# A change to a kernel

A Trainium2 kernel in raw Bass. Each change is traced through the code before it is run; then its result is given, and at the end why.

## The inputs

The reference program's inputs, by name, type and shape:

~~~text
L0_attn_x: float32 [4, 1024, 256]
L0_attn_Wq: float32 [256, 256]
L0_attn_bq: float32 [256]
L0_attn_Wk: float32 [256, 256]
L0_attn_bk: float32 [256]
L0_attn_Wv: float32 [256, 256]
L0_attn_bv: float32 [256]
L0_attn_Wo: float32 [256, 256]
L0_attn_bo: float32 [256]
L0_ffn_w_gate: float32 [8, 256]
L0_ffn_W1: float32 [8, 256, 1024]
L0_ffn_b1: float32 [8, 1024]
L0_ffn_W2: float32 [8, 1024, 256]
L0_ffn_b2: float32 [8, 256]
L1_attn_h_filter: float32 [4, 256]
L1_attn_g_filter: float32 [4, 256]
L1_attn_h_synth: float32 [4, 256]
L1_attn_g_synth: float32 [4, 256]
L1_attn_norm_gamma: float32 [256]
L1_attn_norm_beta: float32 [256]
L1_ffn_gate_w: float32 [8, 256]
L1_ffn_w1: float32 [8, 256, 256]
L1_ffn_b1: float32 [8, 256]
L1_ffn_w2: float32 [8, 256, 256]
L1_ffn_b2: float32 [8, 256]
~~~

## The kernel

This version passes the check below. Parts that the changes do not touch are left out, as marked.

~~~python
from contextlib import ExitStack
import concourse.bass as bass
from concourse import mybir
FP32 = mybir.dt.float32
BF16 = mybir.dt.bfloat16
I32 = mybir.dt.int32
ALU = mybir.AluOpType
ACT = mybir.ActivationFunctionType
AX = mybir.AxisListType
P = 128
B, S, D = 4, 1024, 256
N = B * S
H, HD = 16, 16
KC = D // P
NT = N // P
TB = S // P
E = 8
NH = B * H
L1, L2 = S // 2, S // 4
HALF = 512
# ... lines 21 to 25 left out
SLOTS = 4
# ... lines 27 to 31 left out
        for sem in self.sems:
            self.nc.gpsimd.sem_clear(sem)
    @staticmethod
    def label(name):
        n = Mem.uses[name] = Mem.uses.get(name, -1) + 1
        return f"{name}_{n}" if n else name
    def sb(self, name, shape, dt=FP32):
        return self.stack.enter_context(self.nc.sbuf_tensor(self.label(name), shape, dt))
    def ps(self, name, shape=(P, HALF), dt=FP32):
        return self.stack.enter_context(self.nc.psum_tensor(self.label(name), list(shape), dt))
    def sem(self, name):
        self.sems.append(self.stack.enter_context(self.nc.semaphore(self.label(name))))
        return self.sems[-1]
def wait_from(eng, sem, value):
    if not isinstance(value, int) or value > 0:
        eng.wait_ge(sem, value)
def wait_apart(eng, spare, sem, value):
    if not isinstance(value, int) or value > 0:
        eng.wait_ge(sem, value)
        eng.sem_inc(spare, 1)
# ... lines 52 to 58 left out
def peeled_ends(eng, count, body):
    body(0, True, False)
    with eng.Fori(1, count - 1) as i:
        body(i, False, False)
    body(count - 1, False, True)
def stage_constants(nc, mem, c):
    c.ident = mem.sb("ident", [P, P])
# ... lines 66 to 83 left out
def stage_project(nc, a, c):
    CH = HALF
    with ExitStack() as stack:
        mem = Mem(nc, stack)
        w = mem.sb("w_qkv", [P, KC, 3 * D])
        bias = mem.sb("b_qk", [P, 2, KC])
        bv = mem.sb("bv_all", [P, D])
        xt = [mem.sb(f"xt{u}", [P, KC, CH]) for u in range(2)]
# ... lines 92 to 102 left out
        spare_p = mem.sem("a_spare")
# ... lines 104 to 160 left out
            def _(pool):
                def second(b):
                    for u in range(2):
                        for m in range(4):
                            wait_apart(pool, spare_p, rest_ready, b * 8 + 4 * u + m + 1)
                            nc.gpsimd.tensor_copy(part[m][:, 1, :], rest[m % 2][:, :]).then_inc(part2_ready, 1)
                peeled(pool, B, second)
# ... lines 168 to 195 left out
def stage_attention(nc, a, c):
    KT = TB
    with ExitStack() as stack:
        mem = Mem(nc, stack)
# ... lines 200 to 215 left out
        spare_p = mem.sem("b_spare")
# ... lines 217 to 253 left out
        with nc.Block() as block:
# ... lines 255 to 305 left out
                def body(g, first, last):
                    for u in range(SLOTS):
                        n = g * SLOTS + u
                        wait_apart(pool, spare_p, pv_done, (n - 1) * 4)
                        nc.gpsimd.tensor_copy(vpad[u % 2][:, :, 0:HD], c.v[:, bass.ds(n, 1), :, :]
                                              .rearrange("p h t r -> p (h t) r")).then_inc(v_copied, 1)
                        if not (last and u >= 2):
                            negate(n + 2, u)
# ... lines 314 to 397 left out
            def _(act):
# ... lines 399 to 402 left out
                def body(g, first, last):
# ... lines 404 to 416 left out
            def _(dve):
# ... lines 418 to 449 left out
                def body(g, first, last):
                    for u in range(SLOTS):
                        n = g * SLOTS + u
                        before = count_before(g, first, last, u)
# ... lines 454 to 469 left out
        self.eng, self.sem, self.count = eng, sem, 0
# ... lines 471 to 476 left out
def stage_output(nc, a, c, w2, w2_loaded):
    PAIRS, HB = TB // 2, TB // 2
    with ExitStack() as stack:
        mem = Mem(nc, stack)
# ... lines 481 to 483 left out
        at = [mem.sb(f"c_attn{u}", [P, 2, D]) for u in range(2)]
        ot = [mem.sb(f"c_attn_t{u}", [P, 2, KC, P]) for u in range(2)]
        p_tr = [mem.ps(f"c_ps_t{u}") for u in range(2)]
        p_y = [mem.ps(f"c_ps_y{u}") for u in range(2)]
# ... lines 488 to 491 left out
        summed, spare, spare_p = mem.sem("c_summed"), mem.sem("c_spare"), mem.sem("c_spare_pool")
        ao = c.ao.rearrange("p (b h) t r -> p b h t r", b=B)
        FC = w2.shape[1] // E
        w2_experts = a.w2_0.rearrange("e (f p) d -> e p f d", p=P)
        tokens = a.x.rearrange("(b h t p) d -> b h p t d", b=B, h=2, p=P)
        with nc.Block() as block:
# ... lines 498 to 510 left out
            def _(pool):
                def add_bias(b):
                    for h in range(2):
                        wait_apart(pool, spare_p, loaded_x[h], b * 16 + 16)
                        nc.gpsimd.tensor_tensor(xin[h][:, :, :], xin[h][:, :, :],
                                                bcast(bo[:, :].unsqueeze(1), [P, HB, D]), ALU.add)\
                            .then_inc(bias_added, 1)
                pool.wait_ge(loaded_b, 16)
                peeled(pool, B, add_bias)
# ... lines 520 to 547 left out
            def _(act):
# ... lines 549 to 553 left out
                def copies(b, first, last):
                    for s in range(PAIRS):
# ... lines 556 to 559 left out
                        nc.scalar.activation(ot[s % 2][:, :, :, :].rearrange("p j c n -> p (j c n)"),
                                             p_tr[s % 2][:, :], ACT.Copy).then_inc(copied, 1)
# ... lines 562 to 580 left out
def stage_load_stats(nc, c, src):
    HB, HALVES = TB // 2, B * 2
    with ExitStack() as stack:
        mem = Mem(nc, stack)
        loaded = [mem.sem(f"l_loaded{h}") for h in range(HALVES)]
        rows = src.rearrange("(i p) d -> p i d", p=P)
        with nc.Block() as block:
            @block.sync
            def _(sp):
                for h in range(HALVES):
                    sp.dma_start(c.y[:, h * HB:(h + 1) * HB, :], rows[:, h * HB:(h + 1) * HB, :])\
                        .then_inc(loaded[h], 16)
            @block.vector
            def _(dve):
                for h in range(HALVES):
                    dve.wait_ge(loaded[h], 16)
                    for i in range(h * HB, (h + 1) * HB):
                        row_stats(nc, c, i)
# ... lines 599 to 601 left out
        mem = Mem(nc, stack)
# ... lines 603 to 628 left out
            def _(act):
                act.wait_ge(var_ready, 1)
                nc.scalar.activation(root[:, :], var[:, :], ACT.Sqrt).then_inc(root_ready, 1)
# ... lines 632 to 635 left out
def stage_gate(nc, c, wgate, rows):
    PAIRS, HB = TB // 2, TB // 2
    with ExitStack() as stack:
        mem = Mem(nc, stack)
        wg = mem.sb("g_w", [P, KC, E])
        st = [mem.sb(f"g_rows{u}", [P, HB, D]) for u in range(2)]
        xt = [mem.sb(f"g_rows_t{u}", [P, 2, KC, P]) for u in range(2)]
# ... lines 643 to 651 left out
        halves = rows.rearrange("(b h t p) d -> b h p t d", b=B, h=2, p=P)
        with nc.Block() as block:
# ... lines 654 to 712 left out
            def _(act):
                def copy_logits(i, s):
                    act.wait_ge(gated, i + 1)
                    wait_from(act, logits_turned, i - 1)
                    nc.scalar.activation(lt[s % 2][:, :, :].rearrange("e j n -> e (j n)"), p_lt[s % 2][0:E, 0:2 * P],
                                         ACT.Copy).then_inc(lt_copied, 1)
                def copy(b, first, last):
                    for s in range(PAIRS):
                        act.wait_ge(turned, b * PAIRS + s + 1)
                        wait_from(act, gated, b * PAIRS + s - 1)
                        nc.scalar.activation(xt[s % 2][:, :, :, :].rearrange("p j c n -> p (j c n)"),
                                             p_tr[s % 2][:, :], ACT.Copy).then_inc(copied, 1)
# ... lines 725 to 729 left out
def stage_route(nc, c, tiles, fixed, rows, sums, late_loads=None, wide=1):
    with ExitStack() as stack:
        mem = Mem(nc, stack)
# ... lines 733 to 765 left out
        with nc.Block() as block:
            @block.sync
            def _(sp):
                for b in range(B):
                    sp.dma_start(sums[b * S:(b + 1) * S, :], rows[b * S:(b + 1) * S, :]).then_inc(sums_copied, 16)
                sp.wait_ge(sums_copied, 16 * B)
# ... lines 772 to 786 left out
            def _(act):
                act.wait_ge(shifted, 1)
                nc.scalar.activation(t["ex"][:, :, :], t["ex"][:, :, :], ACT.Exp).then_inc(ex_done, 1)
                if late_loads is not None:
                    late_loads(act)
            @block.vector
            def _(dve):
# ... lines 794 to 814 left out
                link(v.tensor_reduce(small["w1"][:, :], t["pr"][:, :, :], axis=AX.X, op=ALU.max))
# ... lines 816 to 818 left out
                link(v.tensor_reduce(small["w2"][:, :], t["pr2"][:, :, :], axis=AX.X, op=ALU.max))
# ... lines 820 to 858 left out
                link(v.tensor_copy(c.owner[:, 0:owners], ownf[:, :]))
                for k, gain in enumerate((small["w1"], small["w2"])):
                    link(v.tensor_copy(value[:, k, :, 0], token[:, :]))
                    link(v.tensor_copy(value[:, k, :, 1], gain[:, :]))
                def outer_products(g, first, last):
                    for u in range(DEEP):
# ... lines 865 to 867 left out
                        v.scalar_tensor_tensor(
                            out=oh_hi[u][:, :, :], in0=bcast(iota_t[:, :].unsqueeze(1), [P, 2, tiles]),
                            scalar=hi[:, k, bass.ds(i, 1)],
                            in1=bcast(value[:, k, bass.ds(i, 1), :].rearrange("p i a -> p (i a)").unsqueeze(2),
                                      [P, 2, tiles]),
                            op0=ALU.is_equal, op1=ALU.mult).then_inc(hi_done, 1)
                peeled_ends(dve, 2 * NT // DEEP, outer_products)
                dve.wait_ge(mapped, 2 * NT)
                link(v.tensor_copy(table[:, :, :].rearrange("p a t -> p (a t)"), p_m[:, 0:2 * tiles]))
                link(v.tensor_scalar(c.scatter[:, 0:tiles], table[:, 0, :], float(N), None, ALU.add))
                link(v.tensor_scalar(c.gather[:, 0:tiles], table[:, 0, :], float(N), float(N - 1), ALU.add, ALU.min))
                link(v.tensor_copy(c.gains[:, 0:tiles], table[:, 1, :]))
            @block.tensor
            def _(pe):
                pe.wait_ge(mask_done, 1)
                pe.wait_ge(made, 7)
                nc.tensor.matmul(p_r[:, 0:G], tri[:, :], maskb[:, :], start=True, stop=True)
                nc.tensor.matmul(p_n[:, 0:G], ones[:, :], maskb[:, :], start=True, stop=True).then_inc(ranked, 1)
                def outer_products(g, first, last):
                    for u in range(DEEP):
                        pe.wait_ge(hi_done, g * DEEP + u + 1)
                        nc.tensor.matmul(p_m[:, 0:2 * tiles], oh_lo[u][:, :],
                                         oh_hi[u][:, :, :].rearrange("p a t -> p (a t)"),
# ... lines 891 to 1092 stand in the diff
    BANKS = FC // 2
    with ExitStack() as stack:
        mem = Mem(nc, stack)
        ig = [[mem.sb(f"m_ig{u}{j}", [P, 1], I32) for j in range(2)] for u in range(2)]
        isc = [[mem.sb(f"m_is{u}{j}", [P, 1], I32) for j in range(2)] for u in range(2)]
        w1s = [mem.sb(f"m_w1{u}", [P, KC * F + FC]) for u in range(2)]
        xg = [mem.sb(f"m_x{u}", [P, 2, D]) for u in range(2)]
        xt = [mem.sb(f"m_xt{u}", [P, KC, T]) for u in range(2)]
        ht = [mem.sb(f"m_ht{u}", [P, FC, T]) for u in range(2)]
        ys = [mem.sb(f"m_y{u}", [P, 2, D]) for u in range(2)]
        p_x = mem.ps("m_ps_x")
        p_h = [mem.ps(f"m_ps_h{n}") for n in range(BANKS)]
        p_y = [mem.ps(f"m_ps_y{j}") for j in range(2)]
        idx_g, idx_s = mem.sem("m_idx_g"), mem.sem("m_idx_s")
        w1_loaded = [mem.sem(f"m_w1_loaded{u}") for u in range(2)]
        gathered = [mem.sem(f"m_gathered{u}") for u in range(2)]
        added = [mem.sem(f"m_added{u}") for u in range(2)]
        x_turned, x_copied = mem.sem("m_x_turned"), mem.sem("m_x_copied")
        h_made, act_done = mem.sem("m_h_made"), mem.sem("m_act_done")
        y_made, y_biased, y_scaled = mem.sem("m_y_made"), mem.sem("m_y_biased"), mem.sem("m_y_scaled")
        spare_p, spare_sp = mem.sem("m_spare"), mem.sem("m_spare_sp")
        assert tiles % 2 == 1
        def sequence(eng, tile):
            tile(0, 0, 0, False)
            with eng.Fori(0, (tiles - 3) // 2) as g:
                for u in (1, 0):
                    tile(g * 2 + 2 - u, u, g + 1 - u, False)
            tile(tiles - 2, 1, (tiles - 3) // 2, False)
            tile(tiles - 1, 0, (tiles - 1) // 2, True)
        with nc.Block() as block:
            @block.sync
            def _(sp):
                owner = sp.alloc_register(Mem.label("owner_sp"))
                def tile(t, u, n, last):
                    wait_apart(sp, spare_sp, act_done, t * FC - FC)
                    sp.reg_load(owner, c.owner[0:1, bass.ds(t, 1)])
                    e = sp.snap(owner, min_val=0, max_val=E - 1)
                    sp.dma_start(w1s[u][:, :], w1[bass.ds(e, 1), :, :].rearrange("e p f -> (e p) f"))\
                        .then_inc(w1_loaded[u], 16)
                sequence(sp, tile)
            @block.gpsimd
            def _(pool):
                def gather(t, u):
                    for j in range(2):
                        wait_apart(pool, spare_p, idx_g, t * 2 + j + 1)
                        pool.indirect_dma_start(out=xg[u][:, j, :], out_offset=None, in_=rows,
                                                in_offset=bass.IndirectOffsetOnAxis(ap=ig[u][j][:, :], axis=0))\
                            .then_inc(gathered[u], 16)
                def add(t, u, n):
                    wait_apart(pool, spare_p, added[1 - u], n * 32 + u * 32)
                    for j in range(2):
                        wait_apart(pool, spare_p, idx_s, t * 2 + j + 1)
                        wait_apart(pool, spare_p, y_scaled, t * 2 + j + 1)
                        pool.indirect_dma_start(out=sums, out_offset=bass.IndirectOffsetOnAxis(ap=isc[u][j][:, :], axis=0),
                                                in_=ys[u][:, j, :], in_offset=None, bounds_check=N - 1,
                                                oob_is_err=False, compute_op=ALU.add).then_inc(added[u], 16)
# ... lines 1149 to 1155 left out
                pool.wait_ge(added[0], (tiles + 1) // 2 * 32)
                pool.wait_ge(added[1], tiles // 2 * 32)
            @block.tensor
            def _(pe):
                owner = pe.alloc_register(Mem.label("owner_pe"))
                def turn_x(t, u, n):
                    pe.wait_ge(gathered[u], n * 32 + 32)
                    wait_from(pe, x_copied, t)
                    for k in range(KC):
                        for j in range(2):
                            at = k * T + j * P
                            mm = nc.tensor.transpose(p_x[:, at:at + P], xg[u][:, j, k * P:(k + 1) * P], c.ident[:, :])
                    mm.then_inc(x_turned, 1)
                def first_product(t, u, n):
                    pe.wait_ge(x_copied, t + 1)
                    pe.wait_ge(w1_loaded[u], n * 16 + 16)
                    for f in range(FC):
                        if f % 2 == 0:
                            wait_from(pe, act_done, t * FC - FC + f + 2)
# ... lines 1175 to 1178 left out
                        if f % 2 == 1:
                            mm.then_inc(h_made, 1)
                def second_product(t, u, e):
                    for j in range(2):
                        wait_from(pe, y_biased, t * 2 - 1 + j)
                        for f in range(FC):
                            if j == 0:
                                pe.wait_ge(act_done, t * FC + f + 1)
# ... lines 1187 to 1189 left out
                        mm.then_inc(y_made, 1)
# ... lines 1191 to 1199 left out
            def _(act):
                def tile(t, u, n, last):
                    for f in range(FC):
                        if f % 2 == 0:
                            act.wait_ge(h_made, t * BANKS + f // 2 + 1)
                        nc.scalar.activation(ht[u][:, f, :], p_h[f // 2][:, f % 2 * T:(f % 2 + 1) * T], func,
                                             bias=w1s[u][:, KC * F + f:KC * F + f + 1]).then_inc(act_done, 1)
                    for j in range(2):
                        act.wait_ge(y_biased, t * 2 + j + 1)
                        nc.scalar.activation(ys[u][:, j, :], ys[u][:, j, :], ACT.Copy,
                                             scale=c.gains[:, bass.ds(t * 2 + j, 1)]).then_inc(y_scaled, 1)
                sequence(act, tile)
            @block.vector
            def _(dve):
                owner = dve.alloc_register(Mem.label("owner_dve"))
                def gather_indices(t, u):
                    for j in range(2):
                        nc.vector.tensor_copy(ig[u][j][:, :], c.gather[:, bass.ds(t * 2 + j, 1)]).then_inc(idx_g, 1)
                def copy_x(t, u):
                    dve.wait_ge(x_turned, t + 1)
                    nc.vector.tensor_copy(xt[u][:, :, :].rearrange("p c n -> p (c n)"), p_x[:, :]).then_inc(x_copied, 1)
                def tile(t, u, n, last):
# ... lines 1222 to 1227 left out
                    wait_from(dve, added[u], n * 32)
                    for j in range(2):
                        nc.vector.tensor_copy(isc[u][j][:, :], c.scatter[:, bass.ds(t * 2 + j, 1)]).then_inc(idx_s, 1)
                        dve.wait_ge(y_made, t * 2 + j + 1)
                        nc.vector.tensor_tensor(ys[u][:, j, :], p_y[j][:, 0:D],
                                                b2[:, bass.ds(e, 1), :].rearrange("p a d -> p (a d)"),
                                                ALU.add).then_inc(y_biased, 1)
# ... lines 1235 to 1239 left out
def stage_to_channels(nc, c):
    with ExitStack() as stack:
        mem = Mem(nc, stack)
# ... lines 1243 to 1245 left out
        with nc.Block() as block:
            @block.vector
            def _(dve):
                nc.vector.memset(c.xe[:, :, :, L1:L1 + 2], 0.0)
                nc.vector.memset(c.xo[:, :, :, 0:1], 0.0)
                with dve.Fori(0, B) as b:
                    for t in range(TB):
                        normalised(nc, c, c.x2[:, bass.ds(b * TB + t, 1), :].rearrange("p a d -> p (a d)"),
                                   b * TB + t).then_inc(ready, 1)
# ... lines 1255 to 1267 left out
            def _(act):
                with act.Fori(0, B) as b:
                    for s, pair in enumerate(PAIRS):
                        act.wait_ge(turned, b * len(PAIRS) + s + 1)
                        dst, at = (c.xe, 0) if s % 2 == 0 else (c.xo, 1)
                        at += (pair[0] // 2) * P
                        nc.scalar.activation(
                            dst[:, :, bass.ds(b, 1), at:at + 2 * P].rearrange("p c b n -> p (c b) n"),
                            p_tr[s][:, :].rearrange("p (c n) -> p c n", c=KC), ACT.Copy).then_inc(copied, 1)
        mem.clear()
def stage_wavelet(nc, a, c):
    with ExitStack() as stack:
        mem = Mem(nc, stack)
# ... lines 1281 to 1298 left out
        loaded, order, made = mem.sem("w_loaded"), mem.sem("w_order"), mem.sem("w_made")
# ... lines 1300 to 1317 left out
        def part(x, at, n, step=1):
            return lambda k: x[:, k, :, at:at + (n - 1) * step + 1:step]
        def of_batch(x, b, at, n, step=1):
            return lambda k: x[:, k, b, at:at + (n - 1) * step + 1:step]
        with nc.Block() as block:
            @block.sync
            def _(sp):
                sp.dma_start(fil[:, :, :, :], a.filters).then_inc(loaded, 16)
# ... lines 1326 to 1336 left out
            def _(dve):
# ... lines 1338 to 1343 left out
                dve.wait_ge(loaded, 16)
# ... lines 1345 to 1429 left out
                def tiles(b):
# ... lines 1431 to 1446 left out
            def _(act):
                def first_tap(dst, src, scalar, sem):
                    nc.scalar.activation(dst, src, ACT.Copy, scale=scalar).then_inc(sem, 1)
                def diagonals(n, count, scalar):
                    for k in range(KC):
                        for j in range(count):
                            last = nc.scalar.activation(diag[:, k, n + j, :], c.ident[:, :], ACT.Copy,
                                                        scale=scalar(j)(k))
# ... lines 1455 to 1474 left out
                act.wait_ge(loaded, 16)
# ... lines 1476 to 1490 left out
                for b in range(B):
                    act.wait_ge(turned, 2 * b + 2)
                    nc.scalar.activation(htt[:, b, :, :, :].rearrange("p c j n -> p (c j n)"),
                                         banks[2 * b + 1][:, :], ACT.Copy).then_inc(ht_copied, 1)
# ... lines 1495 to 1577 left out
def stage_affine(nc, a, c, weight_loads):
    HB = TB // 2
    with ExitStack() as stack:
        mem = Mem(nc, stack)
        gamma = mem.sb("n_gamma", [P, D])
        beta = mem.sb("n_beta", [P, D])
        loaded, moved, scaled = mem.sem("n_loaded"), mem.sem("n_moved"), mem.sem("n_scaled")
        summed, spare = mem.sem("n_summed"), mem.sem("n_spare")
        loaded_b = mem.sem("n_loaded_beta")
        with nc.Block() as block:
            @block.sync
            def _(sp):
                sp.dma_start(beta[:, :], a.beta.partition_broadcast(P)).then_inc(loaded_b, 16)
                sp.dma_start(gamma[:, :], a.gamma.partition_broadcast(P)).then_inc(loaded, 16)
            @block.scalar
            def _(act):
                weight_loads(act)
            @block.gpsimd
            def _(pool):
                pool.wait_ge(loaded_b, 16)
                with pool.Fori(0, B * 2) as h:
                    part = c.x2[:, bass.ds(h * HB, HB), :]
                    nc.gpsimd.tensor_tensor(part, part, bcast(beta[:, :].unsqueeze(1), [P, HB, D]), ALU.add)\
                        .then_inc(moved, 1)
            @block.vector
            def _(dve):
                def flat(x, i):
                    return x[:, bass.ds(i, 1), :].rearrange("p a d -> p (a d)")
                def scale(i):
                    nc.vector.scalar_tensor_tensor(out=flat(c.y, i), in0=flat(c.y, i), scalar=c.mean[:, bass.ds(i, 1)],
                                                   in1=gamma[:, :], op0=ALU.subtract, op1=ALU.mult).then_inc(scaled, 1)
                def add(i):
                    dve.wait_ge(scaled, i + 1)
                    nc.vector.scalar_tensor_tensor(out=flat(c.y, i), in0=flat(c.y, i), scalar=c.rstd[:, bass.ds(i, 1)],
                                                   in1=flat(c.x2, i), op0=ALU.mult, op1=ALU.add).then_inc(summed, 1)
# ... lines 1613 to 1615 left out
                dve.wait_ge(loaded, 16)
# ... lines 1617 to 1627 left out
def stage_store(nc, c, out):
    HB, HALVES, BUFS = TB // 2, B * 2, 4
    with ExitStack() as stack:
        mem = Mem(nc, stack)
        st = [mem.sb(f"s_rows{u}", [P, HB, D]) for u in range(BUFS)]
        ready = mem.sem("s_ready")
        stored = [mem.sem(f"s_stored{u}") for u in range(BUFS)]
        rows = out.rearrange("(i p) d -> p i d", p=P)
        with nc.Block() as block:
            @block.vector
            def _(dve):
                for h in range(HALVES):
                    wait_from(dve, stored[h % BUFS], 16 * (h // BUFS))
                    for t in range(HB):
                        last = normalised(nc, c, st[h % BUFS][:, t, :], h * HB + t)
                    last.then_inc(ready, 1)
            @block.sync
            def _(sp):
                for h in range(HALVES):
                    sp.wait_ge(ready, h + 1)
                    sp.dma_start(rows[:, h * HB:(h + 1) * HB, :], st[h % BUFS][:, :, :]).then_inc(stored[h % BUFS], 16)
                for u in range(BUFS):
                    sp.wait_ge(stored[u], 16 * (HALVES // BUFS))
class Names:
    pass
def build(nc, a, out):
    Mem.uses = {}
# ... lines 1655 to 1658 left out
    rows = [dram(f"rows{n}", [N, D]) for n in range(2)]
    sums = [dram(f"sums{n}", [N, D]) for n in range(2)]
# ... lines 1661 to 1664 left out
    CAP = int(1.25 * N / E) // P
    with ExitStack() as stack:
        mem = Mem(nc, stack)
# ... lines 1668 to 1673 left out
        c.gather = mem.sb("gather", [P, most], I32)
        c.scatter = mem.sb("scatter", [P, most], I32)
        c.gains = mem.sb("gains", [P, most])
        c.owner = mem.sb("owner", [P, most], I32)
        with ExitStack() as inner:
            m = Mem(nc, inner)
            w2 = m.sb("w2", [P, E * (F0 // P), D])
# ... lines 1681 to 1683 left out
            half = E * (F0 // P) * D // 2
# ... lines 1685 to 1690 left out
            FC = F0 // P
            stage_output(nc, a, c, w2, w2_loaded)
            stage_rstd(nc, c)
            b2 = late[:, E * F0:E * (F0 + D)].rearrange("p (e d) -> p e d", e=E)
            stage_gate(nc, c, a.gate_0, rows[0])
            def late_loads(act):
                act.dma_start(b2, a.b2_0.partition_broadcast(P)).then_inc(b_loaded, 16)
                for e in range(E // 2, E):
                    act.dma_start(w2[:, e * FC:(e + 1) * FC, :], a.w2_0[e].rearrange("(f p) d -> p f d", p=P))\
                        .then_inc(w2_loaded, 16)
            stage_route(nc, c, most, None, rows[0], sums[0], late_loads, WIDE)
            with nc.Block() as block:
                @block.tensor
                def _(pe):
                    pe.wait_ge(w2_loaded, 16 * E)
                @block.vector
                def _(dve):
                    dve.wait_ge(b_loaded, 16)
            stage_experts_wide(nc, c, units, F0, a.w1_0, w2, b2, ACT.Gelu, rows[0], sums[0])
            m.clear()
        with ExitStack() as inner:
            m = Mem(nc, inner)
            c.y = m.sb("y", [P, NT, D])
            c.x2 = m.sb("x2", [P, NT, D])
            with ExitStack() as inner2:
                m2 = Mem(nc, inner2)
                c.xe = m2.sb("x_even", [P, KC, B, L1 + 2])
                c.xo = m2.sb("x_odd", [P, KC, B, L1 + 2])
                stage_load_stats(nc, c, sums[0])
                stage_rstd(nc, c)
                stage_to_channels(nc, c)
                stage_wavelet(nc, a, c)
# ... lines 1723 to 1735 stand in the diff
            stage_gate(nc, c, a.gate_1, rows[1])
            stage_route(nc, c, CAP * E, CAP, rows[1], sums[1])
            with nc.Block() as block:
# ... lines 1739 to 1748 stand in the diff
def kernel(**inputs):
    import numpy as np
    import concourse.bacc as bacc
    from concourse.bass_utils import run_bass_kernel_spmd
    g = {k: np.asarray(v) for k, v in inputs.items()}
    J = S // (2 * P)
    x = g["L0_attn_x"].reshape(B, J, P, 2, D).transpose(0, 1, 3, 2, 4).reshape(N, D)
    taps = np.stack([g["L1_attn_" + n] for n in ("h_filter", "g_filter", "h_synth", "g_synth")])
    arrays = {
        "x": x, "xt": x.T,
        "wqkv": np.concatenate([g["L0_attn_W" + n].T for n in "qkv"], axis=1),
        "bqk": np.stack([g["L0_attn_b" + n].reshape(KC, P) for n in "qk"]).transpose(2, 0, 1),
        "bv": g["L0_attn_bv"], "wo": g["L0_attn_Wo"].T, "bo": g["L0_attn_bo"],
        "gate_0": g["L0_ffn_w_gate"].T,
        "w1_0": np.concatenate([
            g["L0_ffn_W1"].reshape(E, KC, P, 4 * D).transpose(0, 2, 1, 3).reshape(E, P, KC * 4 * D),
            g["L0_ffn_b1"].reshape(E, 4 * D // P, P).transpose(0, 2, 1)], axis=2),
# ... lines 1766 to 1772 stand in the diff
    a = Names()
    feed = {}
    for name, array in arrays.items():
        feed["in_" + name] = np.ascontiguousarray(array)
        handle = nc.dram_tensor("in_" + name, array.shape, mybir.dt.from_np(array.dtype), kind="ExternalInput")
        a.__dict__[name] = handle.ap()
    out = nc.dram_tensor("out_rows", [N, D], FP32, kind="ExternalOutput").ap()
    build(nc, a, out)
    r = run_bass_kernel_spmd(nc, [feed], core_ids=[0])
    rows = r.results[0]["out_rows"]
    return rows.reshape(B, J, 2, P, D).transpose(0, 1, 3, 2, 4).reshape(B, S, D)
~~~

## The check

Each version is built for the chip and then run in the instruction-level simulator with its race detector on. The run must end, and the outputs must be finite and agree with the reference within bounds. A version can fail by a data race, a semaphore race, a deadlock, NaN or inf, wrong values, a read of memory that it has not written, or a refusal by the build. The simulator fills memory that was never written with NaN and refuses most reads of bytes that still belong to an earlier tile. The race detector takes semaphore waits and drains, with what follows from them, as order. Queue order serves between TensorE's matmuls and transposes, except in the row-tile case below; on another engine it does not order a compute instruction's write after an earlier compute instruction's read, whatever the distance. It also counts as data races, when nothing orders them, two engines on one PSUM bank and 32-partition quadrant, reads included; two matmuls from different row tiles of one tiling mode into one bank and quadrant; and two Pool instructions in which different Q7 cores both read or both write the same 16 partitions, the cores being counted from each operand's start partition. A wait on an engine's compute instruction covers its earlier compute instructions. Most reads of SBUF or PSUM bytes last written under another tensor's name are refused, padding included.

## Change 1, to the kernel above

~~~diff
--- before.py
+++ after.py
@@ -891,202 +891,150 @@
                                          start=(first and u == 0), stop=(last and u == DEEP - 1)).then_inc(mapped, 1)
                 peeled_ends(pe, 2 * NT // DEEP, outer_products)
         mem.clear()
-def stage_experts(nc, c, tiles, fixed, F, w1, w2, b1, b2, func, rows, sums):
-    FC = F // P
-    HW = min(F, HALF)
-    STEP, AHEAD = (2, 2) if fixed is None else (2 * fixed, fixed)
+def stage_experts_columns(nc, c, per, w1, w2, b1, b2, func, rows, sums, finish=None):
+    FC, T = D // P, per * P
+    TH = T // 2
+    BANKS = (per + 1) // 2
     with ExitStack() as stack:
         mem = Mem(nc, stack)
-        ig = [mem.sb(f"m_ig{u}", [P, 1], I32) for u in range(AHEAD)]
-        isc = [mem.sb(f"m_is{u}", [P, 1], I32) for u in range(2)]
-        xg = [mem.sb(f"m_x{u}", [P, D]) for u in range(AHEAD)]
-        xt = [mem.sb(f"m_xt{u}", [P, KC, P]) for u in range(2)]
-        hs = [mem.sb(f"m_h{u}", [P, F]) for u in range(2)]
-        ht = [mem.sb(f"m_ht{u}", [P, FC, P]) for u in range(2)]
-        ys = [mem.sb(f"m_y{u}", [P, D]) for u in range(2)]
-        p_x, p_y = mem.ps("m_ps_x"), mem.ps("m_ps_y")
-        BUFS = 2 if F <= HALF else 1
-        p_hs = [mem.ps(f"m_ps_h{u}", (P, max(F, HALF))) for u in range(BUFS)]
-        p_t = mem.ps("m_ps_t", (P, max(F, HALF)))
+        ig = [mem.sb(f"m_ig{j}", [P, 1], I32) for j in range(2 * per)]
+        isc = [mem.sb(f"m_is{j}", [P, 1], I32) for j in range(2 * per)]
+        xg = [mem.sb(f"m_x{u}", [P, per, D]) for u in range(2)]
+        xt = [mem.sb(f"m_xt{u}", [P, KC, T]) for u in range(2)]
+        ht = [mem.sb(f"m_ht{u}", [P, FC, T]) for u in range(2)]
+        ys = [mem.sb(f"m_y{u}", [P, per, D]) for u in range(2)]
+        p_x = [mem.ps(f"m_ps_x{n}") for n in range(BANKS)]
+        p_h = [mem.ps(f"m_ps_h{f}") for f in range(FC)]
+        p_y = [mem.ps(f"m_ps_y{n}") for n in range(2)]
         idx_g, idx_s = mem.sem("m_idx_g"), mem.sem("m_idx_s")
-        gathered = [mem.sem(f"m_gathered{u}") for u in range(AHEAD)]
-        added = [mem.sem(f"m_added{u}") for u in range(2)]
+        gathered = [[mem.sem(f"m_gathered{u}{n}") for n in range(BANKS)] for u in range(2)]
+        added = mem.sem("m_added")
         x_turned, x_copied = mem.sem("m_x_turned"), mem.sem("m_x_copied")
-        h_made, biased, act_done = mem.sem("m_h_made"), mem.sem("m_biased"), mem.sem("m_act_done")
-        h_turned, h_copied = mem.sem("m_h_turned"), mem.sem("m_h_copied")
+        h_made, act_done = mem.sem("m_h_made"), mem.sem("m_act_done")
         y_made, y_biased, y_scaled = mem.sem("m_y_made"), mem.sem("m_y_biased"), mem.sem("m_y_scaled")
-        spare_p = mem.sem("m_spare")
-        halves = F // HW
+        def chunks(n):
+            return range(2 * n, min(2 * n + 2, per))
+        def bank_of(half):
+            return (0, 1) if half == 0 else (2,)
         with nc.Block() as block:
-            def steps(eng, body):
-                peeled_ends(eng, tiles // STEP, body)
             @block.gpsimd
             def _(pool):
-                def gather(t, u):
-                    wait_apart(pool, spare_p, idx_g, t + 1)
-                    pool.indirect_dma_start(out=xg[u][:, :], out_offset=None, in_=rows,
-                                            in_offset=bass.IndirectOffsetOnAxis(ap=ig[u][:, :], axis=0))\
-                        .then_inc(gathered[u], 16)
-                def add(t, u):
-                    wait_apart(pool, spare_p, idx_s, t + 1)
-                    wait_apart(pool, spare_p, y_scaled, t + 1)
-                    pool.indirect_dma_start(out=sums, out_offset=bass.IndirectOffsetOnAxis(ap=isc[u][:, :], axis=0),
-                                            in_=ys[u][:, :], in_offset=None, bounds_check=N - 1, oob_is_err=False,
-                                            compute_op=ALU.add).then_inc(added[u], 16)
-                for u in range(AHEAD):
-                    gather(u, u)
-                def body(g, first, last):
-                    t = g * STEP
-                    for u in range(STEP):
-                        if not (last and u >= STEP - AHEAD):
-                            gather(t + u + AHEAD, u % AHEAD)
-                        if first and u == 0:
-                            continue
-                        before = [t * 8 + (u // 2) * 16, t * 8 + ((u - 1) // 2) * 16]
-                        if fixed is None:
-                            wait_apart(pool, spare_p, added[u % 2], before[u % 2])
-                        elif u - 1 in (0, fixed):
-                            wait_apart(pool, spare_p, added[0], before[0])
-                            wait_apart(pool, spare_p, added[1], before[1])
-                        add(t + u - 1, (u - 1) % 2)
-                steps(pool, body)
-                if fixed is None:
-                    pool.wait_ge(added[0], 8 * tiles)
-                add(tiles - 1, 1)
-                for u in range(2):
-                    pool.wait_ge(added[u], 8 * tiles)
+                def gather(e):
+                    for j in range(per):
+                        pool.wait_ge(idx_g, e * per + j + 1)
+                        pool.indirect_dma_start(out=xg[e % 2][:, j, :], out_offset=None, in_=rows,
+                                                in_offset=bass.IndirectOffsetOnAxis(ap=ig[e % 2 * per + j][:, :], axis=0))\
+                            .then_inc(gathered[e % 2][j // 2], 16)
+                def add(e):
+                    wait_from(pool, added, e * per * 16)
+                    for j in range(per):
+                        pool.wait_ge(idx_s, e * per + j + 1)
+                        pool.wait_ge(y_scaled, e * per + j + 1)
+                        pool.indirect_dma_start(out=sums,
+                                                out_offset=bass.IndirectOffsetOnAxis(ap=isc[e % 2 * per + j][:, :], axis=0),
+                                                in_=ys[e % 2][:, j, :], in_offset=None, bounds_check=N - 1,
+                                                oob_is_err=False, compute_op=ALU.add).then_inc(added, 16)
+                gather(0)
+                for e in range(E):
+                    if e + 1 < E:
+                        gather(e + 1)
+                    add(e)
+                if finish is None:
+                    pool.wait_ge(added, E * per * 16)
+            if finish is not None:
+                @block.sync
+                def _(sp):
+                    sp.wait_ge(added, E * per * 16)
+                    finish.loads_and_stores(sp)
             @block.tensor
             def _(pe):
-                def turn_x(g, u):
-                    t, a = g * STEP + u, u % AHEAD
-                    pe.wait_ge(gathered[a], g * (STEP // AHEAD * 16) + (u // AHEAD * 16 + 16))
-                    wait_from(pe, x_copied, t)
+                def turn_x(e, n):
+                    pe.wait_ge(gathered[e % 2][n], (e // 2 + 1) * len(chunks(n)) * 16)
+                    wait_from(pe, x_copied, (e - 1) * BANKS + n + 1)
                     for k in range(KC):
-                        mm = nc.tensor.transpose(p_x[:, k * P:(k + 1) * P], xg[a][:, k * P:(k + 1) * P], c.ident[:, :])
+                        for j in chunks(n):
+                            at = (k * 2 + j % 2) * P
+                            mm = nc.tensor.transpose(p_x[n][:, at:at + P], xg[e % 2][:, j, k * P:(k + 1) * P],
+                                                     c.ident[:, :])
                     mm.then_inc(x_turned, 1)
-                owner = [pe.alloc_register(Mem.label("owner_pe")) for u in range(2)]
-                def load_owner(t, u):
-                    if fixed is None:
-                        pe.reg_load(owner[u], c.owner[0:1, bass.ds(t, 1)])
-                def expert(g, u):
-                    if fixed is None:
-                        return pe.snap(owner[u % 2], min_val=0, max_val=E - 1)
-                    return g * 2 + u // fixed
-                def first_product(t, u, e):
-                    pe.wait_ge(x_copied, t + 1)
-                    for half in range(halves):
-                        wait_from(pe, biased, t * halves + (half - BUFS * halves + 1))
+                def first_product(e, half):
+                    pe.wait_ge(x_copied, e * BANKS + bank_of(half)[-1] + 1)
+                    for f in range(FC):
+                        wait_from(pe, act_done, (2 * e + half - 1) * FC + f + 1)
                         for k in range(KC):
-                            mm = nc.tensor.matmul(p_hs[u % BUFS][:, half * HW:(half + 1) * HW], xt[u][:, k, :],
-                                                  w1[:, bass.ds(e * KC + k, 1), half * HW:(half + 1) * HW]
-                                                  .rearrange("p a f -> p (a f)"),
+                            mm = nc.tensor.matmul(p_h[f][:, 0:TH], w1[:, e * KC + k, f * P:(f + 1) * P],
+                                                  xt[e % 2][:, k, half * TH:(half + 1) * TH],
                                                   start=(k == 0), stop=(k == KC - 1))
                         mm.then_inc(h_made, 1)
-                def turn_h(t, u):
-                    for half in range(halves):
-                        pe.wait_ge(act_done, t * halves + half + 1)
-                        wait_from(pe, h_copied, t * halves + half - halves + 1)
-                        for j in range(HW // P):
-                            at = half * HW + j * P
-                            mm = nc.tensor.transpose(p_t[:, at:at + P], hs[u][:, at:at + P], c.ident[:, :])
-                        mm.then_inc(h_turned, 1)
-                def second_product(t, u, e):
-                    wait_from(pe, y_biased, t)
+                def second_product(e, j):
+                    pe.wait_ge(act_done, (2 * e + ((j + 1) * P > TH)) * FC + FC)
+                    wait_from(pe, y_biased, e * per + j - 1)
                     for f in range(FC):
-                        if f % (HW // P) == 0:
-                            pe.wait_ge(h_copied, t * halves + f // (HW // P) + 1)
-                        mm = nc.tensor.matmul(p_y[:, 0:D], ht[u][:, f, :],
-                                              w2[:, bass.ds(e * FC + f, 1), :].rearrange("p a d -> p (a d)"),
-                                              start=(f == 0), stop=(f == FC - 1))
+                        mm = nc.tensor.matmul(p_y[(e * per + j) % 2][:, 0:D], ht[e % 2][:, f, j * P:(j + 1) * P],
+                                              w2[:, e * FC + f, :], start=(f == 0), stop=(f == FC - 1))
                     mm.then_inc(y_made, 1)
-                def body(g, first, last):
-                    t = g * STEP
-                    for u in range(STEP):
-                        first_product(t + u, u % 2, expert(g, u))
-                        if not (last and u == STEP - 1):
-                            turn_x(g + (u + 1) // STEP, (u + 1) % STEP)
-                        if not (first and u == 0):
-                            second_product(t + u - 1, (u + 1) % 2, expert(g, u - 1))
-                        if not (last and u == STEP - 1):
-                            load_owner(t + u + 1, (u + 1) % 2)
-                        turn_h(t + u, u % 2)
-                load_owner(0, 0)
-                turn_x(0, 0)
-                steps(pe, body)
-                second_product(tiles - 1, 1, expert(tiles // STEP - 1, STEP - 1))
+                for n in range(BANKS):
+                    turn_x(0, n)
+                for e in range(E):
+                    first_product(e, 0)
+                    first_product(e, 1)
+                    for j in range(per):
+                        second_product(e, j)
+                        if j >= per - BANKS and e + 1 < E:
+                            turn_x(e + 1, j - (per - BANKS))
             @block.scalar
             def _(act):
-                def scale_y(t, u):
+                def middle(e, half):
+                    for f in range(FC):
+                        act.wait_ge(h_made, (2 * e + half) * FC + f + 1)
+                        nc.scalar.activation(ht[e % 2][:, f, half * TH:(half + 1) * TH], p_h[f][:, 0:TH], func,
+                                             bias=b1[:, e * FC + f:e * FC + f + 1]).then_inc(act_done, 1)
+                def scale(e, j):
+                    t = e * per + j
                     act.wait_ge(y_biased, t + 1)
-                    nc.scalar.activation(ys[u][:, :], ys[u][:, :], ACT.Copy, scale=c.gains[:, bass.ds(t, 1)])\
-                        .then_inc(y_scaled, 1)
-                def copy_x(t, u):
-                    act.wait_ge(x_turned, t + 1)
-                    wait_from(act, h_made, (t - 1) * halves)
-                    nc.scalar.activation(xt[u][:, :, :].rearrange("p c n -> p (c n)"), p_x[:, 0:D], ACT.Identity)\
-                        .then_inc(x_copied, 1)
-                def body(g, first, last):
-                    t = g * STEP
-                    for u in range(STEP):
-                        for half in range(halves):
-                            act.wait_ge(biased, (t + u) * halves + half + 1)
-                            span = hs[u % 2][:, half * HW:(half + 1) * HW]
-                            nc.scalar.activation(span, span, func).then_inc(act_done, 1)
-                        if not (last and u == STEP - 1):
-                            copy_x(t + u + 1, (u + 1) % 2)
-                        if not (first and u == 0):
-                            scale_y(t + u - 1, (u + 1) % 2)
-                copy_x(0, 0)
-                steps(act, body)
-                scale_y(tiles - 1, 1)
+                    nc.scalar.activation(ys[e % 2][:, j, :], ys[e % 2][:, j, :], ACT.Copy,
+                                         scale=c.gains[:, t:t + 1]).then_inc(y_scaled, 1)
+                for e in range(E):
+                    middle(e, 0)
+                    middle(e, 1)
+                    for j in range(per):
+                        scale(e, j)
+                if finish is not None:
+                    finish.roots_and_rows(act)
             @block.vector
             def _(dve):
-                owner = [dve.alloc_register(Mem.label("owner_dve")) for u in range(2)]
-                def load_owner(t, u):
-                    if fixed is None:
-                        dve.reg_load(owner[u], c.owner[0:1, bass.ds(t, 1)])
-                def expert(g, u):
-                    if fixed is None:
-                        return dve.snap(owner[u % 2], min_val=0, max_val=E - 1)
-                    return g * 2 + u // fixed
-                def gather_indices(t, u):
-                    nc.vector.tensor_copy(ig[u][:, :], c.gather[:, bass.ds(t, 1)]).then_inc(idx_g, 1)
-                def bias_h(t, u, e):
-                    wait_from(dve, h_turned, (t - 1) * halves)
-                    for half in range(halves):
-                        dve.wait_ge(h_made, t * halves + half + 1)
-                        nc.vector.tensor_tensor(hs[u][:, half * HW:(half + 1) * HW],
-                                                p_hs[u % BUFS][:, half * HW:(half + 1) * HW],
-                                                b1[:, bass.ds(e, 1), half * HW:(half + 1) * HW]
-                                                .rearrange("p a f -> p (a f)"), ALU.add).then_inc(biased, 1)
-                def copy_h(t, u):
-                    wait_from(dve, y_made, t - 1)
-                    for half in range(halves):
-                        dve.wait_ge(h_turned, t * halves + half + 1)
-                        nc.vector.tensor_copy(ht[u][:, :, :].rearrange("p f n -> p (f n)")[:, half * HW:(half + 1) * HW],
-                                              p_t[:, half * HW:(half + 1) * HW]).then_inc(h_copied, 1)
-                def bias_y(t, u, e):
+                def indices(e):
+                    wait_from(dve, added, (e - 1) * per * 16)
+                    for j in range(per):
+                        nc.vector.tensor_copy(ig[e % 2 * per + j][:, :], c.gather[:, e * per + j:e * per + j + 1])\
+                            .then_inc(idx_g, 1)
+                    for j in range(per):
+                        nc.vector.tensor_copy(isc[e % 2 * per + j][:, :], c.scatter[:, e * per + j:e * per + j + 1])\
+                            .then_inc(idx_s, 1)
+                def copy_x(e, n):
+                    dve.wait_ge(x_turned, e * BANKS + n + 1)
+                    cols = len(chunks(n)) * P
+                    nc.vector.tensor_copy(xt[e % 2][:, :, n * 2 * P:n * 2 * P + cols],
+                                          p_x[n][:, :].rearrange("p (c n) -> p c n", c=KC)[:, :, 0:cols])\
+                        .then_inc(x_copied, 1)
+                def bias_y(e, j):
+                    t = e * per + j
                     dve.wait_ge(y_made, t + 1)
-                    wait_from(dve, added[u], (t - u) * 8)
-                    nc.vector.tensor_copy(isc[u][:, :], c.scatter[:, bass.ds(t, 1)]).then_inc(idx_s, 1)
-                    nc.vector.tensor_tensor(ys[u][:, :], p_y[:, 0:D], b2[:, bass.ds(e, 1), :]
-                                            .rearrange("p a d -> p (a d)"), ALU.add).then_inc(y_biased, 1)
-                def body(g, first, last):
-                    t = g * STEP
-                    for u in range(STEP):
-                        bias_h(t + u, u % 2, expert(g, u))
-                        if not (last and u >= STEP - AHEAD):
-                            gather_indices(t + u + AHEAD, u % AHEAD)
-                        if not (first and u == 0):
-                            bias_y(t + u - 1, (u + 1) % 2, expert(g, u - 1))
-                        if not (last and u == STEP - 1):
-                            load_owner(t + u + 1, (u + 1) % 2)
-                        copy_h(t + u, u % 2)
-                for u in range(AHEAD):
-                    gather_indices(u, u)
-                load_owner(0, 0)
-                steps(dve, body)
-                bias_y(tiles - 1, 1, expert(tiles // STEP - 1, STEP - 1))
+                    nc.vector.tensor_tensor(ys[e % 2][:, j, :], p_y[t % 2][:, 0:D], b2[:, e, :], ALU.add)\
+                        .then_inc(y_biased, 1)
+                indices(0)
+                indices(1)
+                for n in range(BANKS):
+                    copy_x(0, n)
+                for e in range(E):
+                    for j in range(per):
+                        bias_y(e, j)
+                        if j >= per - BANKS and e + 1 < E:
+                            copy_x(e + 1, j - (per - BANKS))
+                    if e + 2 < E:
+                        indices(e + 2)
+                if finish is not None:
+                    finish.statistics(dve)
         mem.clear()
 def stage_experts_wide(nc, c, tiles, F, w1, w2, b2, func, rows, sums):
     FC, T = F // P, 2 * P
@@ -1723,13 +1671,13 @@
             stage_rstd(nc, c)
             w1 = m.sb("w1_1", [P, E * KC, D])
             w2 = m.sb("w2_1", [P, E * KC, D])
-            b1 = m.sb("b1_1", [P, E, D])
+            b1 = m.sb("b1_1", [P, E * KC])
             b2 = m.sb("b2_1", [P, E, D])
             loaded = m.sem("loaded_1")
             def weight_loads(act):
                 act.dma_start(w1[:, :, :], a.w1_1.rearrange("e (c p) f -> p (e c) f", p=P)).then_inc(loaded, 16)
                 act.dma_start(w2[:, :, :], a.w2_1.rearrange("e (c p) f -> p (e c) f", p=P)).then_inc(loaded, 16)
-                act.dma_start(b1[:, :, :], a.b1_1.partition_broadcast(P)).then_inc(loaded, 16)
+                act.dma_start(b1[:, :], a.b1_1).then_inc(loaded, 16)
                 act.dma_start(b2[:, :, :], a.b2_1.partition_broadcast(P)).then_inc(loaded, 16)
             stage_affine(nc, a, c, weight_loads)
             stage_rstd(nc, c)
@@ -1739,10 +1687,13 @@
                 @block.tensor
                 def _(pe):
                     pe.wait_ge(loaded, 64)
+                @block.scalar
+                def _(act):
+                    act.wait_ge(loaded, 64)
                 @block.vector
                 def _(dve):
                     dve.wait_ge(loaded, 64)
-            stage_experts(nc, c, CAP * E, CAP, D, w1, w2, b1, b2, ACT.Silu, rows[1], sums[1])
+            stage_experts_columns(nc, c, CAP, w1, w2, b1, b2, ACT.Silu, rows[1], sums[1])
             stage_load_stats(nc, c, sums[1])
             stage_rstd(nc, c)
             stage_store(nc, c, out)
@@ -1766,7 +1717,7 @@
         "w2_0": g["L0_ffn_W2"], "b2_0": g["L0_ffn_b2"],
         "filters": taps.reshape(4, 4, KC, P).transpose(3, 2, 0, 1),
         "gamma": g["L1_attn_norm_gamma"], "beta": g["L1_attn_norm_beta"],
-        "gate_1": g["L1_ffn_gate_w"].T, "w1_1": g["L1_ffn_w1"].transpose(0, 2, 1), "b1_1": g["L1_ffn_b1"],
+        "gate_1": g["L1_ffn_gate_w"].T, "w1_1": g["L1_ffn_w1"].transpose(0, 2, 1), "b1_1": g["L1_ffn_b1"].reshape(E * KC, P).T,
         "w2_1": g["L1_ffn_w2"].transpose(0, 2, 1), "b2_1": g["L1_ffn_b2"],
     }
     nc = bacc.Bacc("TRN2", target_bir_lowering=False, num_devices=1)
~~~

### Trace

1. Hunks in order.
   - `stage_experts` is replaced by `stage_experts_columns`. With CAP = int(1.25·4096/8)//128 = 5: per = 5, T = 640, TH = 320, FC = KC = 2, BANKS = 3. New buffers are ten `ig` and ten `isc`, and pairs of `xg`, `xt`, `ht`, `ys`. PSUM has `p_x`×3, `p_h`×2, `p_y`×2. All loops are Python loops with integer waits. `finish` is None.
   - `b1` shrinks from [P, E, D] to [P, 16] and is loaded by a plain DMA from `a.b1_1`.
   - A scalar-engine wait on `loaded` ≥ 64 is added, and the call changes.
   - The host array becomes `reshape(E * KC, P).T`.

2. Space. PSUM: 3+2+2 = 7 tiles of 512 fp32, one bank each, of 8. SBUF per partition: each of `xg`, `xt`, `ht`, `ys` takes 2·5120 = 10240 bytes, about 40 KiB in all against about 13 KiB before, and `b1` gives back about 8 KiB. Live beside them are `y` and `x2` (64 KiB) and the weights (16+16+8 KiB), about 145 KiB. The left-out outer buffers prevent an exact total, but `x_even` and `x_odd` (about 32 KiB) have already been released by then. Nothing here approaches the roughly 208 KiB that is usable.

3. Layout. Is the transposed bias right? Column e·2+f, partition p holds b1[e, f·128+p]. The first product puts hidden unit f·128+p on partition p of `p_h[f]`, with lhsT `w1[:, e * KC + k, f * P:(f + 1) * P]` and rhs 320 token columns. So `bias=b1[:, e * FC + f:e * FC + f + 1]` matches. The second product takes lhsT `ht[..., j * P:(j + 1) * P]` and rhs `w2[:, e * FC + f, :]`, giving tokens by D. The old expert number for tile t was t//5 (STEP 10, `g * 2 + u // fixed`), and e·5+j agrees. ACT reads `b1` after its added wait on 64.

4. The odd chunk. chunks(0) = 0,1; chunks(1) = 2,3; chunks(2) = 4. For j = 4, `at` is 0 and 256, so `p_x[2]` holds columns 0–127 and 256–383. `copy_x` views it as c = 2 by 256 and reads `[:, :, 0:128]`, exactly the written columns. It fills `xt` columns 512–639. No unwritten PSUM is read.

5. First product reads. Half 0 reads `xt` columns 0–319, chunks 0 to 2, and waits x_copied ≥ 3e+2, banks 0 and 1. Half 1 reads 320–639 and waits 3e+3. For e = 0 these are 2 and 3; for e = 7, 23 and 24. DVE makes 24 increments in that order.

6. `p_h` reuse. The write at (e, half, f) waits act_done ≥ (2e+half−1)·2+f+1. At e = 0, half 0 this is ≤ 0 and skipped; at half 1 it is 1, then 2; at e = 1, half 0 it is 3, then 4. That is the ACT read of the same bank one use earlier. The two f use different banks, so PE and ACT do not meet in one.

7. Second product. j = 0,1 need act_done 4e+2. For j = 2, 384 > 320 selects 4e+4, and its columns 256–383 do straddle both halves. `p_y[t % 2]` waits y_biased ≥ t−1, which is the read at t−2. The last, t = 39, waits 38.

8. `p_x` and `xg`. `turn_x(e, n)` waits x_copied ≥ 3(e−1)+n+1, the previous copy of that bank. It waits gathered[e%2][n] at (e//2+1)·32, or ·16 for n = 2. Could gather(e+2) fill the count early? gather(e+2) waits `idx_g` for indices(e+2), which DVE issues after bias_y(e,4), hence after y_made and the PE's turn_x(e). No. The same chain orders the rewrite of `xg[e%2]` after its transposes, since PE matmuls complete in program order, as the Trainium skill's TensorE page states.

9. Index tiles. `indices(e+2)` waits `added` ≥ (e+1)·80, all five adds of e and earlier. The `isc` reads are therefore over. The `ig` reads of gather(e) are over too, because those adds need y_scaled, which needs the gathered data through turn_x. First trips: indices(0) and indices(1) wait on 0 and −80, skipped. Last: indices(7) at e = 5 waits 480.

10. `ys`. `bias_y(e, j)` writes `ys[e % 2]` without its own wait on `added`; add(e−2) read it. Is that ordered? indices(e) stands at the end of DVE's body e−2 and waits `added` ≥ (e−1)·80, so add(e−2) is complete before any bias_y(e). For e = 2 that is 80, for e = 7 it is 480. ACT scales after y_biased, and the add waits y_scaled.

11. `xt` and `ht`. copy_x(e+1) overwrites what first_product(e−1) read; x_turned comes from PE after that. middle(e) overwrites what second_product(e−2) read; h_made of e comes later on PE. Both follow from PE order plus a wait.

12. Shared `added`. Five DMAs in flight increment one semaphore, but waits are only on totals e·80, and add(e) is issued only after e·80 is reached, so no other increments can meet them. Within an expert the five scatter DMAs overlap. Do they share a row? A token holds one slot in an expert, and padding lies above N−1 and is dropped by `bounds_check=N - 1`. The two experts of one token are separated by `wait_from(pool, added, e * per * 16)`.

13. Deadlock. Pool: gather(0), gather(1), add(0), gather(2), and so on. gather(e+1) needs indices(e+1), which waits on add(e−1), already issued. PE at e, j = 2..4 turns x(e+1), which needs only gather(e+1). DVE's copy_x(e+1, j−2) sits after bias_y(e, j), and PE puts second_product(e, j) before turn_x, the same order. ACT finishes both middles before scaling, and PE needs no scale. No cycle.

14. Removed `wait_apart` on Pool. The spare increments vanish; the waits remain with integer values before indirect DMAs. Semaphore meaning is unchanged. Whether several waits before one Pool DMA need separating is not shown, so the verdict does not lean on it.

15. Ends. Pool waits 8·5·16 = 640 before the block ends and `mem.clear()`. The last act_done wait, 32, equals the count. ACT's PSUM read with an SBUF bias and fp32 matmuls of 320 columns are legal forms, already used in the wide stage at 256 columns and under the 512 limit.

16. Forecast. No fault emerges. The riskiest access is `ys` rewritten by `bias_y`, closed by `wait_from(dve, added, (e - 1) * per * 16)` in `indices`. The residual risks are the left-out lines and the plain Pool waits. A pass is expected.

Verdict before the run: it passes the check (chance of passing: 86 in 100).

### Result

The version passed the check. It also gave the right result on a Trainium2 chip.

## Why change 1 passed

A near version failed with a semaphore race:

~~~text
SemaphoreRace: PE (I-9529) waits for semaphore $111 m_gathered0_1 >= 32, which can be met by Pool (I-9161) (incremented it to 16), Pool (I-9165) (incremented it to 32) and also by Pool (I-9181) (incremented it to 48), Pool (I-9185) (incremented it to 64): on hardware the wait may pass after either.
~~~

From that version to this one:

~~~diff
--- before.py
+++ after.py
@@ -908,5 +908,5 @@
         p_y = [mem.ps(f"m_ps_y{n}") for n in range(2)]
         idx_g, idx_s = mem.sem("m_idx_g"), mem.sem("m_idx_s")
-        gathered = [mem.sem(f"m_gathered{n}") for n in range(BANKS)]
+        gathered = [[mem.sem(f"m_gathered{u}{n}") for n in range(BANKS)] for u in range(2)]
         added = mem.sem("m_added")
         x_turned, x_copied = mem.sem("m_x_turned"), mem.sem("m_x_copied")
@@ -925,5 +925,5 @@
                         pool.indirect_dma_start(out=xg[e % 2][:, j, :], out_offset=None, in_=rows,
                                                 in_offset=bass.IndirectOffsetOnAxis(ap=ig[e % 2 * per + j][:, :], axis=0))\
-                            .then_inc(gathered[j // 2], 16)
+                            .then_inc(gathered[e % 2][j // 2], 16)
                 def add(e):
                     wait_from(pool, added, e * per * 16)
@@ -950,5 +950,5 @@
             def _(pe):
                 def turn_x(e, n):
-                    pe.wait_ge(gathered[n], (e + 1) * len(chunks(n)) * 16)
+                    pe.wait_ge(gathered[e % 2][n], (e // 2 + 1) * len(chunks(n)) * 16)
                     wait_from(pe, x_copied, (e - 1) * BANKS + n + 1)
                     for k in range(KC):
~~~

The riskiest point is PE's wait for gathered rows while two experts' gathers are in flight. Pool issues `gather(0)` and then `gather(1)` before `add(0)`. `indices(0)` and `indices(1)` skip their `added` waits, so both gathers can be in flight before PE has passed its first wait.

In the near version both incremented `gathered[j // 2]`. The message shows it: PE's wait on `m_gathered0_1 >= 32` can be met by I-9161 and I-9165, and also by I-9181 and I-9185. Likely these are j = 0, 1 of experts 0 and 1. The Trainium skill's DMA page gives the rule: when two DMAs in flight share a semaphore, the later one's engine completions can fill the count before the earlier has landed.

Here `.then_inc(gathered[e % 2][j // 2], 16)` separates neighbouring experts, and `(e // 2 + 1) * len(chunks(n)) * 16` counts only one parity. The next gather on that semaphore, e+2, needs `indices(e + 2)`. DVE issues those after `bias_y(e, 4)`, hence after `y_made` and after PE's `turn_x(e, n)`, so it cannot arrive early. The j = 0, 1 pair still shares one semaphore, but PE waits for both.

The trace in hindsight. The forecast was right. Step 8 decided it: it asked whether a later gather could fill the count early and closed e+2 by the DVE and PE chain. It left implicit that e+1 uses the other parity's semaphore, which is what the near version lacked.

Step 9 is false in one detail: "indices(0) and indices(1) wait on 0 and −80". The values are −80 and 0; both are skipped.

Step 12, one slot per token in an expert, rests on left-out routing lines. Step 15's comparison with the wide stage rests partly on left-out matmul lines. Step 2's total was incomplete, as it said. The pass settles space and step 14's doubt about plain Pool waits for this kernel, in the checker and on the chip.

When a change issues the next tile's gather before the present tile's wait has passed, and that wait does not take the total of both, check that the two DMAs increment different semaphores, unless the later one is ordered after the increments that the wait counts, and that the next DMA on each semaphore that the wait does not count is ordered after the wait on the earlier one or after the increments that this wait counts.
